# A change to a kernel

A Trainium2 kernel in raw Bass. Each change is traced through the code before it is run; then its result is given, and at the end why.

## The inputs

From the reference program:

~~~python
kernel_name = 'mk_conv_attn_hybrid_d2_conv_nchw512_r4_dbc99f'
~~~

The reference program's inputs, by name, type and shape:

~~~text
x: float32 [16, 128, 28, 28]
L0_conv_dw_w: float32 [128, 1, 3, 3]
L0_conv_dw_b: float32 [128]
L0_conv_bn1_g: float32 [128]
L0_conv_bn1_b: float32 [128]
L0_conv_bn1_m: float32 [128]
L0_conv_bn1_v: float32 [128]
L0_conv_pw_w: float32 [128, 128, 1, 1]
L0_conv_pw_b: float32 [128]
L0_conv_bn2_g: float32 [128]
L0_conv_bn2_b: float32 [128]
L0_conv_bn2_m: float32 [128]
L0_conv_bn2_v: float32 [128]
L1_attn_Wq: float32 [128, 128]
L1_attn_Wk: float32 [128, 128]
L1_attn_Wv: float32 [128, 128]
L1_ffn_Wr: float32 [128, 8]
L1_ffn_W1: float32 [8, 128, 512]
L1_ffn_b1: float32 [8, 512]
L1_ffn_W2: float32 [8, 512, 128]
L1_ffn_b2: float32 [8, 128]
~~~

## The kernel

This version passes the check below. Parts that the changes do not touch are left out, as marked.

~~~python
from contextlib import ExitStack
import concourse.bass as bass
from concourse import mybir
F32 = mybir.dt.float32
F16 = mybir.dt.float16
BF16 = mybir.dt.bfloat16
I32 = mybir.dt.int32
U32 = mybir.dt.uint32
ALU = mybir.AluOpType
ACT = mybir.ActivationFunctionType
AX = mybir.AxisListType
P = 128
IMAGES, SIDE = 16, 28
L = SIDE * SIDE
HALF = L // 2
TOKENS = IMAGES * L
TT, NT = 112, 7
PAD = SIDE + 2
TAPS = 9
PARTS, GROUP_CHANNELS = 4, 32
PLANE = PAD * PAD
EPS = 1e-5
GROUP = 4
DW_THRESH, PW_THRESH = 4.0, 0.001
Q_THRESH, K_THRESH, V_THRESH = 0.25, 0.25, 0.3
E, HID = 8, 512
FC = HID // P
WSCALE = 64.0
TILE = 256
REGION = TOKENS + TILE
TILES = (2 * TOKENS + E * (TILE - 1)) // TILE
# ... lines 32 to 36 left out
BANK = 512
DEEP = 4
# ... lines 39 to 45 left out
SUM_DEEP, SUM_AHEAD = 4, 2
# ... lines 47 to 56 left out
WEIGHTS_FROM, WEIGHTS_TO = 1, E + 1
CHANNEL_PARAMETERS = ("dw_b", "pw_b", "bn1_g", "bn1_b", "bn1_m", "bn1_v", "bn2_g", "bn2_b", "bn2_m", "bn2_v")
GN = 2 * NT
LOGITS = NT * P
# ... lines 61 to 64 left out
DVE_STEPS = {"x": 4, "norm": 7, "z": 16}
def build(nc, a, out):
# ... lines 67 to 72 left out
    with ExitStack() as ctx:
# ... lines 74 to 77 left out
        psum = [ctx.enter_context(nc.psum_tensor(f"pair_{n}", [P, 2 * BANK], F32)) for n in "abcd"]
        pa, pb, pc, pd = psum
        ident = sb("ident", [P, P], F32)
        ident16 = sb("ident16", [P, P], F16)
        group_avg = sb("group_avg", [P, P], F32)
        before = sb("before", [P, P], BF16)
# ... lines 84 to 94 left out
        avg_all = sb("avg_all", [P, P], F32)
# ... lines 96 to 112 left out
        gs = sb("gs", [P, 32], F32)
# ... lines 114 to 131 left out
        sq = part(L // 2).bitcast(BF16)
        sk = part(L // 2).bitcast(BF16)
        sv = part(NT * P // 2)[0:TT, :].bitcast(BF16)
        seen_g = sb("seen_g", [P, NT * (L + TT)], BF16)
        seen = seen_g[0:TT, :]
        t2 = part(2 * L).rearrange("p (u l) -> p u l", u=2)
        t2_all = sb("t2_all", [P, IMAGES * L], F32)
        staged = t2_all[:, IMAGES * L - 2 * E * HID:IMAGES * L].rearrange("p (n e h) -> p n e h", n=2, e=E)
# ... lines 140 to 182 left out
        S = {n: sem(n) for n in (
            "w_loaded", "pool_const", "w_turned", "w_copied", "consts_ready", "bn_var", "bn_root",
            "dve_taps", "taps_ready", "dve_set", "b2_split", "b2_moved",
            "x_loaded_0", "x_loaded_1", "again_0", "again_1", "gstat_ready", "gmean_ready", "gvar_ready", "xn_ready", "xhi_ready", "xlo_ready", "plane_out", "stacked_0", "stacked_1", "tile_gate", "plane_gate", "conv_ready",
            "h1_ready", "pwm_ready", "pw_ready", "h2_ready", "x1_ready",
            "stats1_ready", "stats2_ready", "var_ready", "root_ready", "norm_ready",
# ... lines 189 to 204 left out
        PAIRS = IMAGES // 2
        def some(value):
            return not (isinstance(value, int) and value <= 0)
        class Step:
            def __init__(self, k, j, u, held=False):
                self.k, self.j, self.u, self.held = k, j, u, held
            def image(self, d):
                if isinstance(self.k, int) and not 0 <= self.k - d < IMAGES:
                    return None
                if isinstance(self.k, int) and self.held != (d == 4 and self.k - d >= HELD):
                    return None
                return self.k - d, self.j + (self.u - d) // 2, (self.u - d) % 2
            def normed(self):
                return self.image(0) or self.image(2) or self.image(4)
        def held_step(i):
            return Step(i + 4, (i + 4) // 2, i % 2, held=True)
        def steps(eng, body, end=STEPS):
# ... lines 222 to 226 left out
            for k in range(LOOP_TO, end):
                body(Step(k, k // 2, k % 2))
        def with_weights(step):
            return isinstance(step.k, int) and WEIGHTS_FROM <= step.k < WEIGHTS_TO
        def table(engine, entries, t, count, most):
            if isinstance(t, int):
                count = min(count, TILES - t)
            return nc.values_load_multi_w_load_instructions(
                entries[0:1, bass.ds(t, count)], engines=[engine], min_val=0, max_val=most,
                skip_runtime_bounds_check_because="VectorE has bounded every entry of the tables")[1]
        def batch_of(t):
# ... lines 238 to 243 stand in the diff
            with nc.allow_non_contiguous_dma(reason="small parameters"):
                for n, name in enumerate(("L1_attn_Wq", "L1_attn_Wk", "L1_attn_Wv")):
                    sp.dma_start(w_raw[:, n, :], a[name]).then_inc(S["w_loaded"], 16)
# ... lines 247 to 257 left out
            for e in range(E):
                sp.dma_start(staged[:, 0, e, :], a["L1_ffn_W1"][e]).then_inc(S["stage_loaded"], 16)
                sp.dma_start(staged[:, 1, e, :].rearrange("p (f d) -> p f d", f=FC),
                             a["L1_ffn_W2"][e].rearrange("(f p) d -> p f d", p=P)).then_inc(S["stage_loaded"], 16)
            sp.wait_ge(S["pad_ready"], 3)
            spare = TILES - LEAST_TILES + 1
# ... lines 264 to 266 left out
            def gate(name, value):
                sp.wait_ge(S[name], value)
                sp.sem_inc(S["plane_gate"], 1)
            def stack_planes(i, j, u):
                if some(64 * j):
                    gate(f"stacked_{u}", 64 * j)
                if some(i - 1):
                    gate("conv_ready", i - 1)
                gate("xhi_ready", i + 1)
                gate("xlo_ready", i + 1)
# ... lines 277 to 281 left out
            def body(step):
                j = step.j
                if with_weights(step):
                    n = step.k - WEIGHTS_FROM
                    sp.wait_ge(S["w_mean"], n + 1)
                    sp.dma_start(staged[P - 1:P, 0, n, :], a["L1_ffn_b1"][n:n + 1]).then_inc(S["b1_loaded"], 16)
                    if n == E - 1:
                        sp.wait_ge(S["w_lo_ready"], 2 * E)
                if step.image(3):
                    i, _, u = step.image(3)
                    sp.wait_ge(S["t2_ready"], i + 1)
                    sp.dma_start(t2_all[:, bass.ds(i * L, L)], t2[:, u, :]).then_inc(S[f"t2_kept_{u}"], 16)
# ... lines 294 to 350 left out
            sp.wait_ge(S["h_ready"], 2 * TILES)
# ... lines 352 to 358 left out
        def _(pool):
# ... lines 360 to 406 left out
            def gate(name, value):
                pool.wait_ge(S[name], value)
                pool.sem_inc(S["gates"], 1)
            rows_end = pool.to_reg(XROWS - 1)
            table_end = pool.to_reg(2 * TOKENS - 1)
            def body(step):
                if step.image(0):
                    i, _, u = step.image(0)
                    gate("xhi_ready", i + 1)
                    G.tensor_tensor(padx[:, 1, 1:1 + SIDE, 1:1 + SIDE], xn64[:, :].rearrange("p (h w) -> p h w", w=SIDE),
                                    padx[:, 0, 1:1 + SIDE, 1:1 + SIDE], ALU.subtract).then_inc(S["xlo_ready"], 1)
                if not step.image(4):
                    return
                i, j, u = step.image(4)
                pool.wait_ge(S["hi_ready"], i + 1)
                G.tensor_tensor(rows[:, u, :, P:2 * P], xf[:, :, :], rows[:, u, :, 0:P], ALU.subtract).then_inc(S["lo_ready"], 1)
# ... lines 423 to 425 left out
            def rows_whole(i):
                gate("lo_ready", i + 1)
                gate("rows_ready", i + 1)
            def send_rows(u, t):
                for k in range(2):
                    pool.indirect_dma_start(
                        xs, bass.IndirectOffsetOnAxis(ap=pos[:, u, t, k:k + 1].bitcast(U32), axis=0),
                        rows[:, u, t, :].bitcast(U32), None, bounds_check=rows_end, oob_is_err=False).then_inc(S[f"sent_{u}"], 16)
# ... lines 434 to 441 stand in the diff
                        y[:, t % STORE_DEEP, s, :], None, bounds_check=table_end, oob_is_err=False).then_inc(S[f"stored_{place}"], 16)
            for t in range(TILES):
                for i in range(HELD, IMAGES):
# ... lines 445 to 451 left out
        def _(pe):
            T = nc.tensor
            pe.wait_ge(S["pool_const"], POOL_CONSTS)
            pe.wait_ge(S["w_loaded"], 16 * W_LOADS)
            for n in range(4):
                last = T.transpose(pa[:, n * P:(n + 1) * P], w_raw[:, n, :], ident[:])
            last.then_inc(S["w_turned"], 1)
# ... lines 459 to 478 stand in the diff
                    ky, kx = tap // 3, tap % 3
                    for h in range(2):
                        for g in range(PARTS):
                            last = T.matmul(pa[g * GROUP_CHANNELS:(g + 1) * GROUP_CHANNELS, h * BANK:h * BANK + HALF], tap_w[:, g, tap, :],
                                            stacked_rows[:, u, g, ky + 14 * h:ky + 14 * h + 14, kx:kx + SIDE],
                                            start=(tap == 0), stop=(tap == TAPS - 1), tile_position=(0, g * GROUP_CHANNELS))
                if end == TAPS:
                    last.then_inc(S["conv_ready"], 1)
            def pointwise(i):
                pe.wait_ge(S["pwm_ready"], i + 1)
                pe.wait_ge(S["h1_ready"], i + 1)
# ... lines 490 to 500 stand in the diff
                last.then_inc(S["t1_ready"], 1)
            def turn_xn(i):
                pe.wait_ge(S["xn1_ready"], i + 1)
                for t in range(NT):
                    last = T.transpose(pb[:, t * P:t * P + TT], xn[:, t, :], ident[0:TT, 0:TT])
                last.then_inc(S["xnt_ready"], 1)
            def project(i, w, ready):
# ... lines 508 to 520 stand in the diff
                pe.wait_ge(S["sq_ready"], i + 1)
                project(i, 1, "k_ready")
            def values(i):
# ... lines 524 to 553 stand in the diff
                        l0 = max(t * TT, h * HALF)
                        last = T.matmul(pc[:, h * BANK + l0 - h * HALF:h * BANK + HALF], sv[:, t * P:(t + 1) * P],
# ... lines 556 to 568 stand in the diff
            def rank(i, pair):
                pe.wait_ge(S["xn2_ready"], i + 1)
                pe.wait_ge(S["chosen_ready"], i + 1)
                T.matmul(pair[:, 0:(NT + 1) * E], before[0:TT, :], chosen[:, :], start=True, stop=False)
                for t in range(NT):
                    n_after = NT - t
                    last = T.matmul(pair[:, (t + 1) * E:(NT + 1) * E].rearrange("p (t e) -> p t e", e=E), ones[0:TT, :],
                                    chosen[:, t * E:(t + 1) * E].rearrange("p (k e) -> p k e", k=1).broadcast_to([TT, n_after, E]),
                                    start=False, stop=(t == NT - 1))
# ... lines 578 to 623 stand in the diff
                pe.wait_ge(S["rank_read"], i)
                pe.wait_ge(S["xn2_ready"], i)
                pe.wait_ge(S["t2_ready"], i + 1)
                for t in range(NT):
                    T.transpose(pa[0:TT, t * P:(t + 1) * P], t2[:, i % 2, t * TT:(t + 1) * TT], ident[:])
                for t in range(NT):
                    last = T.matmul(pa[0:TT, LOGITS + t * E:LOGITS + (t + 1) * E], t2[:, i % 2, t * TT:(t + 1) * TT], wr_c[:], start=True, stop=True)
                last.then_inc(S["t2t_ready"], 1)
# ... lines 632 to 634 left out
            pe.wait_ge(S["rank_read"], HELD)
            def hidden(t):
                w0 = experts[t] * HID
                hp, slot = (pb, pc)[t % 2], t % DEEP
                if some(2 * (t - 1)):
                    pe.wait_ge(S["g_ready"], 2 * (t - 1))
                pe.wait_ge(S[f"xrt_loaded_{slot}"], 16 * (t // DEEP) + 16)
                for f in range(FC):
                    for m, (wp, xp) in enumerate(((0, 0), (0, 1), (1, 0))):
                        last = T.matmul(hp[:, f * TILE:(f + 1) * TILE], w1[:, wp, bass.ds(w0 + f * P, P)],
                                        xrt[:, slot, xp, :], start=(m == 0), stop=(m == 2))
                    if f % GELU_HALF == GELU_HALF - 1:
                        last.then_inc(S["h_ready"], 1)
            def output(t):
                w0, c0 = experts[t] * HID, experts[t] * P
                if some(t - 1):
                    pe.wait_ge(S["y_copied"], t - 1)
                pe.wait_ge(S["ghl_ready"], 2 * t + 2)
                for s in range(2):
                    b0 = (t % 2) * BANK + s * P
                    dst = pd[:, b0:b0 + P]
                    T.matmul(dst, two_rows[:], b2[:, bass.ds(c0, P)], start=True, stop=False)
                    for f in range(FC):
                        for m, (wp, gp) in enumerate(((0, 0), (1, 0), (0, 1))):
                            last = T.matmul(dst, ghl[:, t % 2, gp, f * TILE + s * P:f * TILE + (s + 1) * P],
                                            w2[:, wp, bass.ds(w0 + f * P, P)], start=False, stop=(f == FC - 1 and m == 2))
                last.then_inc(S["y_ready"], 1)
# ... lines 662 to 668 left out
            pe.wait_ge(S["t2_ready"], IMAGES)
            hidden(1)
            for t in range(TILES):
                for i in range(HELD, IMAGES):
                    if t == HELD_AT[i - HELD]:
                        held_t2(i)
                    if t == HELD_AT[i - HELD] + 8:
                        rank(i, pa)
                if t + 2 < TILES:
                    hidden(t + 2)
                if (t + 3) % TAKE == 0 and t + 3 < TILES:
                    take_experts(t + 3, min(TAKE, TILES - t - 3))
                output(t)
            def turn_sum(i):
                if some(i + 1 - SUM_DEEP):
                    pe.wait_ge(S["o_ready"], i + 1 - SUM_DEEP)
                pe.wait_ge(S["ysum_ready"], i + 1)
                for t in range(NT):
                    last = T.transpose(psum[i % SUM_DEEP][:, t * P:t * P + TT], ysum[:, i % SUM_DEEP, t, :], ident[0:TT, 0:TT])
                last.then_inc(S["yt_ready"], 1)
            for i in range(IMAGES):
                turn_sum(i)
        @block.scalar
        def _(act):
            A = nc.scalar
# ... lines 694 to 697 left out
            act.wait_ge(S["bn_var"], 1)
            A.activation(bn[:, :, 1], bn[:, :, 0], ACT.Sqrt).then_inc(S["bn_root"], 1)
# ... lines 700 to 709 stand in the diff
                A.activation(padx[:, 0, 1:1 + SIDE, 1:1 + SIDE], xn64[:, :].rearrange("p (h w) -> p h w", w=SIDE),
                             ACT.Identity).then_inc(S["xhi_ready"], 1)
            def first_relu(i):
                if some(i):
                    act.wait_ge(S["pw_ready"], i)
                act.wait_ge(S["conv_ready"], i + 1)
                A.activation(h1[:, :].rearrange("p (h c) -> p h c", h=2), halves(pa), ACT.Relu,
                             scale=bn[:, 0, 2:3], bias=bn[:, 0, 7:8]).then_inc(S["h1_ready"], 1)
            def second_relu(i):
                if some(i):
                    act.wait_ge(S["x1_ready"], i)
                act.wait_ge(S["pw_ready"], i + 1)
                A.activation(h2[:, :].rearrange("p (h c) -> p h c", h=2), halves(pa), ACT.Relu,
                             scale=bn[:, 1, 6:7], bias=bn[:, 1, 7:8]).then_inc(S["h2_ready"], 1)
            def norm_rows(out_, pair, n0, ts, done, width=P):
                for t in ts:
                    last = A.activation(out_[:, t, 0:width], pair[0:TT, t * P:t * P + width], ACT.Identity,
                                        scale=rstd[0:TT, n0 + t:n0 + t + 1], bias=shift[0:TT, n0 + t:n0 + t + 1])
                if NT - 1 in ts:
                    last.then_inc(S[done], 1)
            def copy_xt(i):
                if some(i):
                    act.wait_ge(S["v_ready"], i)
# ... lines 733 to 745 stand in the diff
                act.wait_ge(S["xn2_ready"], i + 1)
                A.activation(rows[:, u, :, 0:P], xf[:, :, :], ACT.Identity).then_inc(S["hi_ready"], 1)
            def high_weights(j):
                act.wait_ge(S["w_centred"], j + 1)
                act.wait_ge(S["b1_loaded"], 16 * j + 16)
                A.activation(w1[:, 0, bass.ds(j * HID, HID)], staged[:, 0, j, :], ACT.Copy, scale=WSCALE).then_inc(S["w_hi_ready"], 1)
                A.activation(w2[:, 0, bass.ds(j * HID, HID)], staged[:, 1, j, :], ACT.Copy, scale=WSCALE).then_inc(S["w_hi_ready"], 1)
            def deviations(step):
                act.wait_ge(S["var_ready"], step.k + 1)
                A.activation(root[:, :], var[:, :], ACT.Sqrt).then_inc(S["root_ready"], 1)
# ... lines 756 to 775 stand in the diff
                    if some(moe[0]):
# ... lines 777 to 782 stand in the diff
            act.wait_ge(S["tables_early"], 1)
            def half_of(tensor, t, h):
                return tensor[:, t % 2, GELU_HALF * h:GELU_HALF * (h + 1), :].rearrange("p f k -> p (f k)")
            def gelu(t):
                hp = (pb, pc)[t % 2]
                if some(2 * (t - 1)):
                    act.wait_ge(S["ghl_ready"], 2 * (t - 1))
                for h in range(2):
                    act.wait_ge(S["h_ready"], 2 * t + h + 1)
                    A.activation(half_of(g, t, h), hp[:, h * BANK:(h + 1) * BANK], ACT.Gelu, scale=1.0 / WSCALE).then_inc(S["g_ready"], 1)
            def high_half(t):
                if some(t - 1):
                    act.wait_ge(S["y_ready"], t - 1)
                for h in range(2):
                    act.wait_ge(S["g_ready"], 2 * t + h + 1)
                    A.activation(ghl[:, t % 2, 0, h * 2 * TILE:(h + 1) * 2 * TILE], half_of(g, t, h), ACT.Copy).then_inc(S["g_hi_ready"], 1)
            def gate_tanh(q, half):
                act.wait_ge(S["arg_ready"], q + 1)
                A.activation(tanh[:, half, :, :], arg[:, half, :, :], ACT.Tanh).then_inc(S["tanh_ready"], 1)
# ... lines 802 to 806 left out
            for t in range(TILES):
                for i in range(HELD, IMAGES):
# ... lines 809 to 827 left out
            for u in range(SUM_DEEP):
                act.wait_ge(S[f"out_{u}"], 16 * IMAGES // SUM_DEEP)
        @block.vector
        def _(dve):
# ... lines 832 to 854 left out
            V.tensor_scalar(bn[:, :, 0], chan_bn[:, :, 3], EPS, None, ALU.add).then_inc(S["bn_var"], 1)
# ... lines 856 to 863 left out
            V.tensor_copy(w_t[:, :, :].rearrange("p n c -> p (n c)"), pa[:, 0:4 * P]).then_inc(S["w_copied"], 1)
            V.tensor_tensor(wr_c[:, :], wr[:, :], pc[:, 0:E], ALU.subtract).then_inc(S["w_copied"], 1)
            V.tensor_scalar(bn[:, 0, 2:3], bn[:, 0, 6:7], 1.0 / (WSCALE * WSCALE), None, ALU.mult).then_inc(S["consts_ready"], 1)
            def make_taps():
# ... lines 868 to 872 left out
                link(V.tensor_tensor(dw64[half:P, :, :], dw64[half:P, :, :], dw16[half:P, :, :], ALU.subtract))
                V.tensor_tensor(tap_w[:, :, :, :].rearrange("p g t c -> p (g t) c"), bc_mid(same[:, :], PARTS * TAPS),
                                bc_last(dw64[:, :, :].rearrange("p g t -> p (g t)"), GROUP_CHANNELS), ALU.mult).then_inc(S["taps_ready"], 1)
            def group_sums(part, image):
                if not image:
                    return
                i, j, u = image
# ... lines 880 to 883 left out
                elif part == 1:
                    V.bn_stats(gst[:, 6:12], xb[:, u, HALF:L]).then_inc(S["dve_w"], 1)
                elif part == 2:
                    dve.wait_ge(S["dve_w"], 3 * i + 1)
                    V.tensor_tensor(gs[:, 0:4], stats[:, 1], stats[:, 1], ALU.mult).then_inc(S["dve_w"], 1)
                elif part == 3:
                    V.tensor_reduce(gs[:, 8:9], stats[:, 1], AX.X, ALU.add)
                elif part == 4:
                    dve.wait_ge(S["dve_w"], 3 * i + 2)
                    V.tensor_reduce(gs[:, 4:5], gs[:, 0:4], AX.X, ALU.add)
                elif part == 5:
                    V.tensor_reduce(gs[:, 5:6], stats[:, 2], AX.X, ALU.add).then_inc(S["dve_w"], 1)
                elif part == 6:
                    dve.wait_ge(S["dve_w"], 3 * i + 3)
                    V.scalar_tensor_tensor(out=gs[:, 9:10], in0=gs[:, 4:5], scalar=float(L // 4), in1=gs[:, 5:6],
# ... lines 899 to 907 stand in the diff
                for t in range(NT):
                    last = V.bn_stats(st[:, 6 * (n0 + t):6 * (n0 + t) + 6], pair[0:TT, t * P:(t + 1) * P])
                last.then_inc(S[done], 1)
            def variances(link, step):
                if step.image(2):
                    dve.wait_ge(S["stats1_ready"], step.image(2)[0] + 1)
                if step.image(4):
                    dve.wait_ge(S["stats2_ready"], step.image(4)[0] + 1)
                stats = st[:, :].rearrange("p (t k) -> p k t", k=6)
                V.tensor_tensor(ln[:, 0, :], stats[:, 1], stats[:, 4], ALU.add)
                V.tensor_tensor(ln[:, 2, :], stats[:, 2], stats[:, 5], ALU.add)
                link(V.tensor_tensor(ln[:, 1, :], stats[:, 1], stats[:, 4], ALU.subtract))
                link(V.tensor_tensor(ln[:, 3, :], ln[:, 1, :], ln[:, 1, :], ALU.mult))
                link(V.scalar_tensor_tensor(out=ln[:, 4, :], in0=ln[:, 3, :], scalar=P / 4.0, in1=ln[:, 2, :], op0=ALU.mult, op1=ALU.add))
                V.tensor_scalar(var[0:TT, 0:GN], ln[:, 4, :], 1.0 / P, EPS, ALU.mult, ALU.add).then_inc(S["var_ready"], 1)
            def scales(link, step, pair):
# ... lines 924 to 926 left out
                if step.image(0):
                    V.tensor_scalar(gs[:, 22:23], rstd[:, GN:GN + 1], WSCALE, None, ALU.mult)
                    V.scalar_tensor_tensor(out=shift[:, GN:GN + 1], in0=gs[:, 16:17], scalar=WSCALE, in1=rstd[:, GN:GN + 1],
                                           op0=ALU.mult, op1=ALU.mult)
                if step.image(4):
                    last_channel = pair[0:TT, 0:NT * P].rearrange("p (t c) -> p c t", c=P)[:, P - 1, :]
# ... lines 933 to 936 left out
            def mask_weights(i):
# ... lines 938 to 943 left out
                V.tensor_scalar(pw_masked[:], w_t[:, 3, :], gs[:, 25:26], None, ALU.mult).then_inc(S["pwm_ready"], 1)
            def add_block(i, j, u):
                link = Chain("dve_x", DVE_STEPS["x"] * i + 2)
                dve.wait_ge(S["h2_ready"], i + 1)
                link(V.tensor_reduce(gs[:, 26:27], h2[:, :], AX.X, ALU.max))
                link(V.tensor_scalar(gs[:, 27:28], gs[:, 26:27], PW_THRESH, None, ALU.is_ge))
                assert link.n + 2 == DVE_STEPS["x"], link.n
                dve.wait_ge(S[f"again_{u}"], 16 * j + 16)
                V.scalar_tensor_tensor(out=x1[:, u, :], in0=h2[:, :], scalar=gs[:, 27:28], in1=x1[:, u, :],
                                       op0=ALU.mult, op1=ALU.add).then_inc(S["x1_ready"], 1)
            def spikes(out_, in_, i, threshold, ready, done):
                dve.wait_ge(S[ready], i + 1)
                V.tensor_scalar(out_, in_, threshold, None, ALU.is_ge).then_inc(S[done], 1)
            def hide_later(i):
                if some(NT * i + NT):
                    dve.wait_ge(S["seen_ready"], NT * i + NT)
                diag = seen.rearrange("p (t k) -> p t k", k=L + TT)[:, :, 0:TT]
                V.tensor_tensor(diag, diag, bc_mid(causal[0:TT, :], NT), ALU.mult).then_inc(S["tri_ready"], 1)
            def add_attention(i, j, u):
                if some(16 * j):
                    dve.wait_ge(S[f"t2_kept_{u}"], 16 * j)
                dve.wait_ge(S["att_ready"], i + 1)
                dve.wait_ge(S["x1_ready"], i + 1)
                V.tensor_tensor(t2[:, u, :].rearrange("p (t h q) -> p h q t", t=NT, h=2),
                                pc[:, :].rearrange("p (h c) -> p h c", h=2)[:, :, 0:HALF].rearrange("p h (q t) -> p h q t", t=NT),
                                x1[:, u, :].rearrange("p (h q t) -> p h q t", h=2, t=NT), ALU.add).then_inc(S["t2_ready"], 1)
            def rt3(k):
                return rt[:, k, :].rearrange("p (t e) -> p t e", e=E)
            def pick(link, values, best, out_mask, parts, image):
                link(V.tensor_reduce(rs[:, best, :], rt3(values), AX.X, ALU.max), parts[0], image)
                link(V.tensor_tensor(rt3(1), rt3(values), bc_last(rs[:, best, :], E), ALU.is_equal), parts[1], image)
                link(V.tensor_tensor(rt3(2), rt3(1), bc_mid(descend[0:TT, :], NT), ALU.mult), parts[2], image)
                link(V.tensor_reduce(rs[:, 3, :], rt3(2), AX.X, ALU.max), parts[3], image)
# ... lines 977 to 988 stand in the diff
                if some(16 * 2 * NT * j):
                    dve.wait_ge(S[f"sent_{u}"], 16 * 2 * NT * j)
                fields = rows[:, u, :, 2 * P:ROW].bitcast(F32)
                V.tensor_scalar(fields[:, :, 0], token[:, :], 2.0, None, ALU.mult)
                V.tensor_scalar(fields[:, :, 1], rs[:, 3, :], -1.0, float(E), ALU.mult, ALU.add)
                V.tensor_tensor(fields[:, :, 2], rs[:, 2, :], rs[:, 0, :], ALU.subtract)
                link(V.tensor_scalar(token[:, :], token[:, :], float(L), None, ALU.add))
                return link
            def place(link, i, u, pair):
                dve.wait_ge(S["rank_ready"], i + 1)
                link(V.tensor_tensor(rt3(7), pair[0:TT, 0:NT * E].rearrange("p (t e) -> p t e", e=E), bc_mid(base[0:TT, :], NT), ALU.add))
                V.tensor_tensor(base[:, :], base[:, :], pair[:, NT * E:(NT + 1) * E], ALU.add).then_inc(S["rank_read"], 1)
                dve.wait_ge(S["rank_read"], i + 1)
# ... lines 1002 to 1004 left out
                link(V.tensor_reduce(rs[:, 11, :], rt3(9), AX.X, ALU.add))
                V.tensor_copy(pos[:, u, :, :].rearrange("p t k -> p k t"), rs[:, 10:12, :]).then_inc(S["rows_ready"], 1)
# ... lines 1007 to 1013 stand in the diff
                    V.scalar_tensor_tensor(out=w[:, 1, bass.ds(j * HID, HID)], in0=staged[:, stage, j, :], scalar=WSCALE,
                                           in1=w[:, 0, bass.ds(j * HID, HID)], op0=ALU.mult, op1=ALU.subtract).then_inc(S["w_lo_ready"], 1)
            def body(step):
# ... lines 1017 to 1058 stand in the diff
                    split_b2()
                if isinstance(step.k, int) and step.k == EARLY_IMAGES + 3:
                    keep_early()
                if isinstance(step.k, int) and step.k == EARLY_IMAGES + 4:
# ... lines 1063 to 1076 left out
            def tile_rows(link, skips, t0, count, first, runs):
# ... lines 1078 to 1082 left out
                V.tensor_scalar(tile_row[:, t0:t0 + count], tcol[:, 1, 0:count], first, None, ALU.add)
# ... lines 1084 to 1126 left out
            def split_b2():
                V.tensor_scalar(b2_tmp[:, 0, :], b2_raw[:, :], WSCALE, None, ALU.mult).then_inc(S["b2_split"], 1)
                dve.wait_ge(S["b2_split"], 1)
                V.scalar_tensor_tensor(out=b2_tmp[:, 1, :], in0=b2_raw[:, :], scalar=WSCALE, in1=b2_tmp[:, 0, :],
                                       op0=ALU.mult, op1=ALU.subtract).then_inc(S["b2_split"], 1)
# ... lines 1132 to 1134 left out
            def fields(q, half):
                f = fld[:, half, :, :, :]
                first = q * DEEP
# ... lines 1138 to 1145 left out
                V.scalar_tensor_tensor(out=arg[:, half, 0:count, :], in0=mine[:, half, 0:count, :], scalar=0.5, in1=f[:, :, :, 2],
                                       op0=ALU.subtract, op1=ALU.mult).then_inc(S["arg_ready"], 1)
                V.tensor_tensor(dest[:, place, 0:count, :], mine[:, half, 0:count, :], f[:, :, :, 0], ALU.add).then_inc(S["dest_ready"], 1)
            def split(t):
                for h in range(2):
                    dve.wait_ge(S["g_hi_ready"], 2 * t + h + 1)
                    V.tensor_tensor(ghl[:, t % 2, 1, h * 2 * TILE:(h + 1) * 2 * TILE], gv(t, h),
                                    ghl[:, t % 2, 0, h * 2 * TILE:(h + 1) * 2 * TILE], ALU.subtract).then_inc(S["ghl_ready"], 1)
            def gv(t, h):
                return g[:, t % 2, 2 * h:2 * h + 2, :].rearrange("p f k -> p (f k)")
            def gate(q, half):
                dve.wait_ge(S["tanh_ready"], q + 1)
                V.tensor_scalar(share[:, half, :, :], tanh[:, half, :, :], 0.5 / WSCALE, 0.5 / WSCALE, ALU.mult, ALU.add).then_inc(S["gate_ready"], 1)
            def gated(t):
# ... lines 1160 to 1163 left out
                b0 = (t % 2) * BANK
                V.tensor_tensor(y[:, t % STORE_DEEP, :, :], pd[:, b0:b0 + 2 * P].rearrange("p (s c) -> p s c", s=2),
                                bc_last(share[:, half, slot, :], P), ALU.mult).then_inc(S["y_copied"], 1)
            fields(0, 0)
            split(0)
            gate(0, 0)
            split(1)
            for t in range(TILES):
                for i in range(HELD, IMAGES):
                    at, step = HELD_AT[i - HELD], held_step(i)
                    norm_link = Chain("dve_norm", DVE_STEPS["norm"] * (i + 4))
                    if t == at + 1:
                        dve.wait_ge(S["t2t_ready"], i + 1)
                        token_stats(pa, NT, "stats2_ready")
                        take_logits(i, pa)
                        variances(norm_link, step)
                    if t == at + 3:
# ... lines 1181 to 1187 stand in the diff
                        V.tensor_tensor(rows[:, i % 2, :, P:2 * P], xf[:, :, :], rows[:, i % 2, :, 0:P], ALU.subtract).then_inc(S["lo_ready"], 1)
                if LATE_TABLES_AT <= t < LATE_TABLES_AT + LATE_PARTS:
                    late_tables(t - LATE_TABLES_AT)
                gated(t)
                if t % DEEP == 2 and t + 2 < TILES:
                    q, half = batch_of(t + 2)
                    fields(q, half)
                if t + 2 < TILES:
                    split(t + 2)
                if t % DEEP == DEEP - 1 and t + 1 < TILES:
                    q, half = batch_of(t + 1)
                    gate(q, half)
            def sum_rows(i):
                if some(i + 1 - SUM_DEEP):
# ... lines 1202 to 1204 left out
            def add_rows(i):
                dve.wait_ge(S["yt_ready"], i + 1)
                if some(16 * (i // SUM_DEEP)):
                    dve.wait_ge(S[f"out_{i % SUM_DEEP}"], 16 * (i // SUM_DEEP))
                V.tensor_tensor(o[:, i % SUM_DEEP, :].rearrange("p (q t) -> p t q", t=NT), psum[i % SUM_DEEP][:, 0:NT * P].rearrange("p (t k) -> p t k", k=P)[:, :, 0:TT],
                                t2_all[:, i * L:(i + 1) * L].rearrange("p (t k) -> p t k", k=TT), ALU.add).then_inc(S["o_ready"], 1)
# ... lines 1211 to 1214 left out
            for i in range(IMAGES):
                if i + SUM_AHEAD < IMAGES:
# ... lines 1217 to 1236 left out
~~~

## The check

Each version is built for the chip and then run in the instruction-level simulator with its race detector on. The run must end, and the outputs must be finite and agree with the reference within bounds. A version can fail by a data race, a semaphore race, a deadlock, NaN or inf, wrong values, a read of memory that it has not written, or a refusal by the build. The simulator fills memory that was never written with NaN and refuses most reads of bytes that still belong to an earlier tile.

## Change 1, to the kernel above

~~~diff
--- before.py
+++ after.py
@@ -238,6 +238,8 @@
             return t // DEEP, t // DEEP % 2
         def store_uses(b, tiles=TILES):
             return sum(1 for t in range(tiles) if t // DEEP % STORE_BATCHES == b)
+        def score_pair(t):
+            return pa if t == 2 else pc
         @block.sync
         def _(sp):
             sp.dma_start(xb[:, 0, :], x_img[0]).then_inc(S["x_loaded_0"], 16)
@@ -434,8 +436,7 @@
             steps(pool, body)
             def store_tile(t):
                 place, slot = t // DEEP % STORE_BATCHES, t % DEEP
-                if t % 2 == 0:
-                    gate("y_copied", min(t + 2, TILES))
+                gate("y_copied", t + 1)
                 for s in range(2):
                     pool.indirect_dma_start(
                         ys, bass.IndirectOffsetOnAxis(ap=dest[:, place, slot, s:s + 1].bitcast(U32), axis=0),
@@ -459,20 +460,28 @@
             T.matmul(pc[:, 0:E], avg_all[:], wr[:], start=True, stop=True).then_inc(S["w_turned"], 1)
             pe.wait_ge(S["w_copied"], 2)
             def group_mean(i):
-                if some(i - 2):
-                    pe.wait_ge(S["sk_ready"], i - 2)
+                if some(i - 1):
+                    pe.wait_ge(S["h2_ready"], i - 1)
                 pe.wait_ge(S["gstat_ready"], i + 1)
-                T.matmul(pc[:, 0:2], group_avg[:], gs[:, 8:10], start=True, stop=True).then_inc(S["gmean_ready"], 1)
+                T.matmul(pa[:, 0:2], group_avg[:], gs[:, 8:10], start=True, stop=True).then_inc(S["gmean_ready"], 1)
             def weight_mean(n):
                 pe.wait_ge(S["stage_loaded"], 32 * E)
-                T.matmul(pc[:, BANK:2 * BANK], avg_all[:], staged[:, 0, n, :], start=True, stop=True).then_inc(S["w_mean"], 1)
+                if some(n):
+                    pe.wait_ge(S["w_hi_ready"], 2 * n)
+                if some(n - 1):
+                    pe.wait_ge(S["sv_ready"], n - 1)
+                T.matmul(pb[:, 0:BANK], avg_all[:], staged[:, 0, n, :], start=True, stop=True).then_inc(S["w_mean"], 1)
             def gate(name, value):
                 pe.wait_ge(S[name], value)
                 pe.sem_inc(S["tile_gate"], 1)
-            def conv(i, j, u, first, end):
+            def conv(step, i, j, u, first, end):
                 if first == 0:
                     if some(i):
                         gate("h2_ready", i)
+                    if step.image(0):
+                        gate("gvar_ready", i + 2)
+                    if step.image(3):
+                        gate("seen_ready", NT * (i - 2) + 3)
                     gate("taps_ready", 1)
                     gate(f"stacked_{u}", 64 * j + 64)
                 for tap in range(first, end):
@@ -490,11 +499,11 @@
                 for h in range(2):
                     last = T.matmul(pa[:, h * BANK:h * BANK + HALF], pw_masked[:], h1[:, h * HALF:(h + 1) * HALF], start=True, stop=True)
                 last.then_inc(S["pw_ready"], 1)
-            def turn_x1(i, u):
-                if some(NT * i - 1):
-                    pe.wait_ge(S["seen_ready"], NT * i - 1)
+            def turn_x1(step, i, u):
+                if with_weights(step):
+                    pe.wait_ge(S["w_centred"], step.k - WEIGHTS_FROM + 1)
                 if some(i):
-                    pe.wait_ge(S["xt_ready"], i)
+                    pe.wait_ge(S["sv_ready"], i)
                 pe.wait_ge(S["x1_ready"], i + 1)
                 for t in range(NT):
                     last = T.transpose(pb[0:TT, t * P:(t + 1) * P], x1[:, u, t * TT:(t + 1) * TT], ident[:])
@@ -508,13 +517,9 @@
                 for c0, c1 in ((0, BANK), (BANK, L)):
                     last = T.matmul(pc[:, c0:c1], w_t[:, w, :], xt[:, c0:c1], start=True, stop=True)
                 last.then_inc(S[ready], 1)
-            def queries(step, i):
+            def queries(i):
                 if some(i):
                     pe.wait_ge(S["t2_ready"], i)
-                if step.image(0):
-                    pe.wait_ge(S["gvar_ready"], i + 3)
-                if with_weights(step):
-                    pe.wait_ge(S["w_centred"], step.k - WEIGHTS_FROM + 1)
                 pe.wait_ge(S["xt_ready"], i + 1)
                 project(i, 0, "q_ready")
             def keys(i):
@@ -524,30 +529,26 @@
                 for t in range(NT):
                     last = T.matmul(pb[0:TT, t * P:(t + 1) * P], xt[:, t * TT:(t + 1) * TT], w_t[:, 2, :], start=True, stop=True)
                 last.then_inc(S["v_ready"], 1)
-            def scores(i, ts):
+            def scores(step, i, ts):
                 for t in ts:
                     width = L - t * TT
                     if t == 0:
                         pe.wait_ge(S["sk_ready"], i + 1)
-                        if some(i - 1):
-                            pe.wait_ge(S["rank_read"], i - 1)
-                    if t == 1:
-                        pe.wait_ge(S["sv_ready"], i + 1)
-                    if t >= 2:
-                        pe.wait_ge(S["seen_ready"], i * NT + t - 1)
-                    pair = (pd, pb)[t % 2]
+                    if t == 2:
+                        pe.wait_ge(S["h2_ready"], min(i + 2, IMAGES) if isinstance(i, int) else i + 2)
+                        if step.image(0):
+                            pe.wait_ge(S["gvar_ready"], i + 4)
+                    if t in (1, 3):
+                        pe.wait_ge(S["seen_ready"], i * NT + (t + 1) // 2)
+                    if t >= 4:
+                        pe.wait_ge(S["seen_ready"], i * NT + t)
                     for c0 in range(0, width, BANK):
                         c1 = min(c0 + BANK, width)
-                        last = T.matmul(pair[0:TT, c0:c1], sk[:, t * TT:(t + 1) * TT], sq[:, t * TT + c0:t * TT + c1], start=True, stop=True)
+                        last = T.matmul(score_pair(t)[0:TT, c0:c1], sk[:, t * TT:(t + 1) * TT], sq[:, t * TT + c0:t * TT + c1], start=True, stop=True)
                     last.then_inc(S["score_ready"], 1)
-            def attend(step, i):
+            def attend(i):
                 pe.wait_ge(S["tri_ready"], i + 1)
                 pe.wait_ge(S["sv_ready"], i + 1)
-                pe.wait_ge(S["sk_ready"], i + 1)
-                if step.image(0):
-                    pe.wait_ge(S["gvar_ready"], i + 4)
-                if with_weights(step):
-                    pe.wait_ge(S["w_centred"], step.k - WEIGHTS_FROM + 1)
                 for h in range(2):
                     tiles = [t for t in range(NT) if t * TT < (h + 1) * HALF]
                     for t in tiles:
@@ -556,13 +557,12 @@
                                         seen[:, t * L + l0:t * L + (h + 1) * HALF], start=(t == 0), stop=(t == tiles[-1]))
                 last.then_inc(S["att_ready"], 1)
             def turn_t2(i, u):
-                scored = min(i + 2, IMAGES) if isinstance(i, int) else i + 2
-                pe.wait_ge(S["seen_ready"], NT * scored)
                 if some(i):
                     pe.wait_ge(S["rank_read"], i)
                 pe.wait_ge(S["t2_ready"], i + 1)
                 for t in range(NT):
                     T.transpose(pd[0:TT, t * P:(t + 1) * P], t2[:, u, t * TT:(t + 1) * TT], ident[:])
+            def logits(u):
                 for t in range(NT):
                     last = T.matmul(pd[0:TT, LOGITS + t * E:LOGITS + (t + 1) * E], t2[:, u, t * TT:(t + 1) * TT], wr_c[:], start=True, stop=True)
                 last.then_inc(S["t2t_ready"], 1)
@@ -578,46 +578,50 @@
                 last.then_inc(S["rank_ready"], 1)
             def body(step):
                 norm, cnv, add, att, moe = (step.image(d) for d in range(5))
+                if with_weights(step):
+                    weight_mean(step.k - WEIGHTS_FROM)
+                if moe:
+                    turn_t2(moe[0], moe[2])
+                if att:
+                    scores(step, att[0], (0,))
                 if norm:
                     group_mean(norm[0])
-                if with_weights(step):
-                    weight_mean(step.k - WEIGHTS_FROM)
+                if moe:
+                    logits(moe[2])
                 if att:
-                    scores(att[0], (0, 1, 2))
+                    scores(step, att[0], (1,))
+                if add:
+                    turn_x1(step, add[0], add[2])
+                if att:
+                    scores(step, att[0], (2, 3))
                 if cnv:
-                    conv(*cnv, 0, 1)
+                    conv(step, *cnv, 0, 1)
                 if att:
-                    scores(att[0], (3,))
+                    scores(step, att[0], (4,))
                 if cnv:
-                    conv(*cnv, 1, 2)
+                    conv(step, *cnv, 1, 4)
                 if att:
-                    scores(att[0], (4,))
+                    scores(step, att[0], (5,))
                 if cnv:
-                    conv(*cnv, 2, 3)
+                    conv(step, *cnv, 4, 5)
                 if att:
-                    scores(att[0], (5, 6))
-                if add:
-                    turn_x1(add[0], add[2])
-                if moe:
-                    turn_t2(moe[0], moe[2])
+                    scores(step, att[0], (6,))
                 if cnv:
-                    conv(*cnv, 3, 4)
+                    conv(step, *cnv, 5, 7)
                 if att:
-                    attend(step, att[0])
-                if cnv:
-                    conv(*cnv, 4, 7)
+                    attend(att[0])
                 if add:
                     turn_xn(add[0])
                 if cnv:
-                    conv(*cnv, 7, 9)
+                    conv(step, *cnv, 7, 9)
                 if add:
-                    queries(step, add[0])
+                    queries(add[0])
                     values(add[0])
                     keys(add[0])
+                if moe:
+                    rank(moe[0], pd)
                 if cnv:
                     pointwise(cnv[0])
-                if moe:
-                    rank(moe[0], pd)
             steps(pe, body)
             def held_t2(i):
                 pe.wait_ge(S["h2_ready"], IMAGES)
@@ -700,10 +704,11 @@
             def halves(pair):
                 return pair[:, :].rearrange("p (h c) -> p h c", h=2)[:, :, 0:HALF]
             act.wait_ge(S["consts_ready"], 1)
-            def group_norm(i, u):
+            def normalise(i, u):
                 if some(i):
                     act.wait_ge(S["xlo_ready"], i)
                 A.activation(xn64[:, :], xb[:, u, :], ACT.Identity, scale=gs[:, 22:23], bias=shift[:, GN:GN + 1]).then_inc(S["xn_ready"], 1)
+            def high_plane(i):
                 if some(16 * i):
                     act.wait_ge(S["plane_out"], 16 * i)
                 act.wait_ge(S["xn_ready"], i + 1)
@@ -733,13 +738,13 @@
                 act.wait_ge(S["xnt_ready"], i + 1)
                 A.activation(xt[:, :].rearrange("p (t k) -> p t k", k=TT), pb[:, 0:NT * P].rearrange("p (t k) -> p t k", k=P)[:, :, 0:TT],
                              ACT.Copy).then_inc(S["xt_ready"], 1)
-            def see(i):
-                for t in range(NT):
+            def see(i, ts):
+                for t in ts:
                     if t == 0:
                         if some(i):
                             act.wait_ge(S["att_ready"], i)
                     act.wait_ge(S["score_ready"], i * NT + t + 1)
-                    A.activation(seen[:, t * L + t * TT:(t + 1) * L], (pd, pb)[t % 2][0:TT, 0:L - t * TT], ACT.Sign).then_inc(S["seen_ready"], 1)
+                    A.activation(seen[:, t * L + t * TT:(t + 1) * L], score_pair(t)[0:TT, 0:L - t * TT], ACT.Sign).then_inc(S["seen_ready"], 1)
             def high_rows(i, j, u):
                 if some(16 * 2 * NT * j):
                     act.wait_ge(S[f"sent_{u}"], 16 * 2 * NT * j)
@@ -756,20 +761,23 @@
             def body(step):
                 norm, cnv, add, att, moe = (step.image(d) for d in range(5))
                 if att:
-                    see(att[0])
-                if with_weights(step):
-                    high_weights(step.k - WEIGHTS_FROM)
+                    see(att[0], range(5))
                 if step.normed():
                     deviations(step)
+                if att:
+                    see(att[0], (5, 6))
+                if step.normed():
                     act.wait_ge(S["norm_ready"], step.k + 1)
                 if add:
                     if some(add[0]):
                         act.wait_ge(S["xnt_ready"], add[0])
                     norm_rows(xn, pb, 0, range(NT), "xn1_ready")
                 if norm:
-                    group_norm(norm[0], norm[2])
+                    normalise(norm[0], norm[2])
                 if add:
                     copy_xt(add[0])
+                if norm:
+                    high_plane(norm[0])
                 if cnv:
                     first_relu(cnv[0])
                 if moe:
@@ -777,6 +785,8 @@
                         act.wait_ge(S["lo_ready"], moe[0])
                     norm_rows(xf, pd, NT, range(NT), "xn2_ready", P - 1)
                     high_rows(*moe)
+                if with_weights(step):
+                    high_weights(step.k - WEIGHTS_FROM)
                 if cnv:
                     second_relu(cnv[0])
             steps(act, body)
@@ -899,9 +909,9 @@
                                            op0=ALU.mult, op1=ALU.add).then_inc(S["gstat_ready"], 1)
             def group_variance(i):
                 dve.wait_ge(S["gmean_ready"], i + 1)
-                V.tensor_scalar(gs[:, 14:15], pc[:, 0:1], 0.25, None, ALU.mult)
-                V.tensor_scalar(gs[:, 15:16], pc[:, 1:2], 1.0 / L, EPS, ALU.mult, ALU.add)
-                V.tensor_scalar(gs[:, 16:17], pc[:, 0:1], -0.25, None, ALU.mult).then_inc(S["gvar_ready"], 1)
+                V.tensor_scalar(gs[:, 14:15], pa[:, 0:1], 0.25, None, ALU.mult)
+                V.tensor_scalar(gs[:, 15:16], pa[:, 1:2], 1.0 / L, EPS, ALU.mult, ALU.add)
+                V.tensor_scalar(gs[:, 16:17], pa[:, 0:1], -0.25, None, ALU.mult).then_inc(S["gvar_ready"], 1)
                 dve.wait_ge(S["gvar_ready"], i + 1)
                 V.scalar_tensor_tensor(out=var[:, GN:GN + 1], in0=gs[:, 14:15], scalar=gs[:, 16:17], in1=gs[:, 15:16], op0=ALU.mult, op1=ALU.add)
             def token_stats(pair, n0, done):
@@ -977,12 +987,14 @@
                 link(V.tensor_tensor(rt3(out_mask), rt3(2), bc_last(rs[:, 3, :], E), ALU.is_equal), parts[4], image)
             def take_logits(i, pair):
                 V.tensor_copy(rt[:, 10, :], pair[0:TT, LOGITS:LOGITS + NT * E]).then_inc(S["logit_read"], 1)
-            def route(i, j, u, following):
+            def route(i, j, u, following, att):
                 link = Chain("dve_z", DVE_STEPS["z"] * i)
                 dve.wait_ge(S["logit_read"], i + 1)
                 dve.wait_ge(S["norm_ready"], i + 5)
                 link(V.tensor_tensor(rt3(0), rt3(10), bc_last(rstd[0:TT, NT:2 * NT], E), ALU.mult), 0, following)
                 pick(link, 0, 0, 4, (1, 2, 3, 4, 5), following)
+                if att:
+                    add_attention(*att)
                 link(V.scalar_tensor_tensor(out=rt[:, 5, :], in0=rt[:, 4, :], scalar=-3.0e38, in1=rt[:, 0, :], op0=ALU.mult, op1=ALU.add), 6, following)
                 pick(link, 5, 2, 6, (None,) * 5, None)
                 V.tensor_tensor(chosen[:, 0:NT * E], rt[:, 4, :], rt[:, 6, :], ALU.add).then_inc(S["chosen_ready"], 1)
@@ -1007,7 +1019,7 @@
                 assert link.n == DVE_STEPS["z"], link.n
             def centre_weights(j):
                 dve.wait_ge(S["w_mean"], j + 1)
-                V.tensor_tensor(staged[0:P - 1, 0, j, :], staged[0:P - 1, 0, j, :], pc[0:P - 1, BANK:2 * BANK], ALU.subtract).then_inc(S["w_centred"], 1)
+                V.tensor_tensor(staged[0:P - 1, 0, j, :], staged[0:P - 1, 0, j, :], pb[0:P - 1, 0:BANK], ALU.subtract).then_inc(S["w_centred"], 1)
             def low_weights(j):
                 dve.wait_ge(S["w_hi_ready"], 2 * j + 2)
                 for w, stage in ((w1, 0), (w2, 1)):
@@ -1017,42 +1029,45 @@
                 norm, cnv, add, att, moe = (step.image(d) for d in range(5))
                 following = step.image(-1) if not isinstance(step.k, int) or step.k + 1 < IMAGES else None
                 norm_link = Chain("dve_norm", DVE_STEPS["norm"] * step.k)
+                if with_weights(step):
+                    centre_weights(step.k - WEIGHTS_FROM)
                 if norm:
                     group_variance(norm[0])
-                if with_weights(step):
-                    centre_weights(step.k - WEIGHTS_FROM)
-                if att:
-                    hide_later(att[0])
+                if moe:
+                    dve.wait_ge(S["t2t_ready"], moe[0] + 1)
+                    token_stats(pd, NT, "stats2_ready")
                 if add:
                     dve.wait_ge(S["t1_ready"], add[0] + 1)
                     token_stats(pb, 0, "stats1_ready")
+                if step.normed():
+                    variances(norm_link, step)
                 if moe:
-                    dve.wait_ge(S["t2t_ready"], moe[0] + 1)
-                    token_stats(pd, NT, "stats2_ready")
                     take_logits(moe[0], pd)
                 if step.normed():
-                    variances(norm_link, step)
                     scales(norm_link, step, pd)
-                if att:
-                    add_attention(*att)
-                if with_weights(step):
-                    low_weights(step.k - WEIGHTS_FROM)
                 if isinstance(step.k, int) and step.k == 0:
                     make_taps()
+                if att:
+                    hide_later(att[0])
                 if moe:
-                    z_link = route(*moe, following)
+                    z_link = route(*moe, following, att)
                 else:
                     for part in range(SUM_PARTS):
                         group_sums(part, following)
+                    if att:
+                        add_attention(*att)
                 if add:
                     spikes(sq[:, :], pc[:, 0:L], add[0], Q_THRESH, "q_ready", "sq_ready")
                 if cnv:
                     mask_weights(cnv[0])
                 if add:
                     spikes(sv[:, :], pb[0:TT, 0:NT * P], add[0], V_THRESH, "v_ready", "sv_ready")
-                    spikes(sk[:, :], pc[:, 0:L], add[0], K_THRESH, "k_ready", "sk_ready")
                 if moe:
                     place(z_link, moe[0], moe[2], pd)
+                if add:
+                    spikes(sk[:, :], pc[:, 0:L], add[0], K_THRESH, "k_ready", "sk_ready")
+                if with_weights(step):
+                    low_weights(step.k - WEIGHTS_FROM)
                 if cnv:
                     add_block(*cnv)
                 if isinstance(step.k, int) and step.k == 2:
@@ -1181,7 +1196,7 @@
                         norm_link.n = DVE_STEPS["norm"] - 4
                         scales(norm_link, step, pa)
                     if t == at + 4:
-                        z_link = route(i, i // 2, i % 2, None)
+                        z_link = route(i, i // 2, i % 2, None, None)
                     if t == at + 9:
                         place(z_link, i, i % 2, pa)
                         dve.wait_ge(S["hi_ready"], i + 1)
~~~

### Trace

1. Hunks in order.
 - `score_pair`: score t=2 uses pa, the others pc.
 - Pool `store_tile`: waits `y_copied` for every tile.
 - `group_mean`: pc to pa. `weight_mean`: pc bank 1 to pb bank 0.
 - `conv`: two new gates.
 - `turn_x1`, `queries`, `scores`, `attend`, `turn_t2`: waits changed; `logits` split off.
 - PE body reordered; `rank` now precedes `pointwise`.
 - ACT: `group_norm` split, `see` split, `high_weights` later.
 - DVE: `group_variance` reads pa, `centre_weights` reads pb, `add_attention` moves inside `route`, `hide_later` and `low_weights` move later, `place` precedes the sk spikes.

2. Step k holds norm=k, cnv=k-1, add=k-2, att=k-3, moe=k-4.
 - pa is taken in the order group mean, score 2, conv, pointwise.
 - At k=5, `group_mean(5)` waits `h2_ready` 4. The previous cnv was image 3, whose relu brings the count to 4.
 - At k=1 no h2 wait is emitted. `gstat_ready` 2 comes from DVE after its own wait on `gvar_ready` 1, so the old mean has been read.

3. Can score 2 overwrite the mean in pa? At k=5, att=2: it waits `h2_ready` 4 and `gvar_ready` i+4=6, which is image 5's increment. At k=17, norm is gone, and `min(16,16)` asks for `h2_ready` 16, given at step 16. Width is 784-224=560 columns, inside two banks.

4. Can conv overwrite score 2 while ACT reads it? For cnv=4 the gate is `NT*(i-2)+3`=17. Image 2 starts at 14, so 17 means t=0,1,2 were read. At k=1 and 2 there is no score, and `gvar_ready` i+2 covers the mean. The conv accumulation groups then have pa to themselves, since scores 4 to 6 go to pc.

5. pc, for att=2 at k=5.
 - Score 0 waits `sk_ready` 3, the last reader of the keys.
 - t=1 waits 15 (t=0 read); t=3 waits 16 (t=0,1 read); t=4 waits 18; t=5 waits 19; t=6 waits 20.
 - `attend` waits `tri_ready` 3, which DVE gives only after `seen_ready` 21.
 - `queries(3)` waits `t2_ready` 3, so attention has been read. Keys wait `sq_ready`.
 Every rewrite of pc has its reader's count.

6. pb: `weight_mean(n)` at k=n+1 follows values of image n-2, read at `sv_ready` n-1; that is the wait. At k=2 the only previous writer is weight mean 0, and `w_hi_ready` 2 implies `w_centred` 1. `turn_x1` waits `w_centred` k and `sv_ready` i. `turn_xn` waits `xn1_ready`, behind stats and norm. Values follow `xt_ready` in `queries`. The removed `seen_ready` wait protected scores in pb, which no longer exist.

7. pd: the scores have left it. `turn_t2` waits `rank_read` i, and the earlier `rank` waited `xn2_ready`. The transposes carry no increment; `logits` signals later. The Trainium skill's TensorE page states that matmuls start and complete in program order, so `t2t_ready` covers the transposes although scores and a group mean stand between.

8. Does the new order form a cycle? PE reaches `turn_x1` after score 1, which needs only `see` t=0. DVE `variances` then needs `t1_ready` and `t2t_ready`. ACT does `see` 0 to 4, then `deviations`. Score 4 needs conv tap 0 and `seen_ready` for t=3, nothing from `variances`. After the root, ACT does `see` 5,6 while DVE runs `scales`, then `hide_later`; PE attends. No cycle here.

9. Later half: `add_attention` inside `route` waits `att_ready`, and PE `attend` waits on nothing in `route`. DVE then needs `q_ready`; PE `queries` needs `t2_ready` and `xt_ready`. `rank` needs `chosen_ready` (route) and `xn2_ready` (after `first_relu`, after conv). `place` needs `rank_ready`, which comes after keys; keys need `sq_ready`, given earlier. The sk spikes may follow `place`, because `rank` does not wait for them. `pointwise` follows and needs `pwm_ready`, given before `place`. `second_relu` then feeds `add_block`. Closed.

10. Weights: ACT `high_weights(j)` needs `b1_loaded`, which SP issues at the head of its step after `w_mean`. DVE `low_weights` comes before `add_block`, and within the step ACT is not blocked on it. At k=8, SP waits `w_lo_ready` 16 before its copy of image 5. Staging starts at column 12544-8192=4352, and image 5 spans 3920 to 4703, so that wait is the needed one.

11. Does DVE need anything from SP before `low_weights(7)`? `t2_kept_1` 32 covers images 1 and 3, copied by step 6. `plane_out` 128 covers images 0 to 7. `group_sums` of image 9 needs x loaded. Buffer 1 becomes free at `xn_ready` 8, at step 7, so a load then suffices; were it issued in step 8 after the w_lo wait, DVE would stall. The loading lines are left out. The same question holds for every step, since parts 0 to 5 now precede `add_attention`. The printed lines show no such cycle.

12. Other buffers. `t2[:, u]` is rewritten two images later, after DVE waited `t2t_ready`. sq, sk and sv are overwritten only after q/k/v ready, which follow the scores and attend on PE. `add_attention` does not touch rt, rs or `dve_z`, so both chain counts stand. Part 6 still has its place. In `high_plane` the waits on `plane_out` and `xn_ready` are kept.

13. Tail: `hidden(0)` in pb is safe by `sv_ready` 16 in the last attend; `hidden(1)` in pc waits `t2_ready` 16, which also implies that score 2 of image 15 left pa before the held images use it. The held `route` passes None for att, whose attention was done at step k=i+3. Pool's `y_copied` t+1 matches DVE's increment for tile t, and nothing in DVE's tile t needs tile t's store.

14. Weighing: the riskiest new access is score 2 in pa between the mean and conv; `gate("seen_ready", NT * (i - 2) + 3)` and the `gvar_ready` waits close it. The remaining doubt is the hidden place of the x load, which could give a deadlock. The forecast is a pass.

Verdict before the run: it passes the check (chance of passing: 80 in 100).

### Result

The version passed the check. It also gave the right result on a Trainium2 chip.

## Why change 1 passed

A near version failed with a semaphore race:

~~~text
SemaphoreRace: SP (I-125) increments semaphore 170:b1_loaded from 16 to 32 and is not ordered after Activation (I-17683)'s wait for it >= 16, which can be met by SP (I-110) (incremented it to 16) and also by this update: on hardware the wait may pass after either.
~~~

From that version to this one:

~~~diff
--- before.py
+++ after.py
@@ -467,4 +467,6 @@
             def weight_mean(n):
                 pe.wait_ge(S["stage_loaded"], 32 * E)
+                if some(n):
+                    pe.wait_ge(S["w_hi_ready"], 2 * n)
                 if some(n - 1):
                     pe.wait_ge(S["sv_ready"], n - 1)
~~~

The easiest place to break was `b1_loaded`, one semaphore that SP raises by 16 per expert. SP issues load n after `sp.wait_ge(S["w_mean"], n + 1)`, and ACT's `high_weights(j)` waits for `16 * j + 16`. The change puts `high_weights` after `first_relu` on ACT and `weight_mean` first on PE.

At step 1, PE's `pointwise(0)` needs only `h1_ready` from ACT. Without another wait, PE could then run `weight_mean(1)`, and SP could raise `b1_loaded` from 16 to 32 while ACT had not yet passed its wait for 16. The near version's message says exactly this; its counts, 16 to 32 against a wait for 16, name load 1 and `high_weights(0)`.

The added `pe.wait_ge(S["w_hi_ready"], 2 * n)` closes it. For n = 1 it asks for 2, and both increments follow ACT's `b1_loaded` wait. The order then runs ACT, PE, `w_mean`, SP.

The kernel before the change had no such line. There `high_weights` stood before `first_relu`, so `h1_ready`, awaited by `pointwise`, already ordered the next mean.

The deciding rule is the one behind the message: an increment that a wait did not count must be ordered after that wait, or after the increments that the wait counted. Its concern also fits the DMA page: with two DMAs in flight on one semaphore, the later one's early completions can fill an earlier wait's count.

The trace in hindsight. The forecast was right, but no step reached the risk that the near version exposes. Step 6 cites `w_hi_ready` only as a guard of pb ("`w_hi_ready` 2 implies `w_centred` 1"), which is true. Step 10 finds that `high_weights(j)` needs `b1_loaded`, yet asks only whether that blocks, not whether SP's next increment could meet the same wait. The line that closes the race was thus quoted and its main job was missed.

The recounts of `seen_ready` 15 to 20, the gate of 17, `gvar_ready` 6 and the staging start of 4352 against image 5 at 3920 to 4703 all hold.

Step 11 left the x load open because its lines are left out. The completed run settles that there is no deadlock.

To carry over. When a semaphore's waiter moves later in its queue and the work that triggers the next increment moves earlier, check that the next increment is still ordered after the previous wait, or after the increments that wait counted, besides checking the data buffers and looking for a deadlock.
